# Sharing the slot-attention exponentials between the Vector and Scalar engines

A Trainium2 kernel in raw Bass, reviewed for correctness before it was run.

## The reference

~~~python
import numpy as np
import jax
import jax.numpy as jnp
def _softmax(x, axis=-1):
    return jax.nn.softmax(x, axis=axis)
def _gelu(x):
    return jax.nn.gelu(x, approximate=True)
def _silu(x):
    return jax.nn.silu(x)
def _sigmoid(x):
    return jax.nn.sigmoid(x)
def _layernorm(x, axis=-1, eps=1e-05):
    m = jnp.mean(x, axis=axis, keepdims=True)
    v = jnp.var(x, axis=axis, keepdims=True)
    return (x - m) / jnp.sqrt(v + eps)
def _scatter_add(tgt, idx, src, axis=0):
    return tgt.at[idx].add(src)
def _segment_sum(src, seg, n):
    return jax.ops.segment_sum(src, seg, n)
kernel_name = 'mk_flamingo_gated_d2_seqx_r8_694671'
def setup_inputs(seed: int=0):
    np.random.seed(seed)
    _w = jnp.asarray
    def _rec_inputs():
        import jax
        import jax.numpy as jnp
        _rk = jax.random.key(seed)
        x = -0.0002928 + 1 * jax.random.normal(jax.random.fold_in(_rk, 1), (16, 56, 128), jnp.float32)
        _lenS = 56 - jax.random.randint(jax.random.fold_in(_rk, 7), (16,), 0, max(1, 56 // 4) + 1, jnp.int32)
        _lenS2 = 1500 - jax.random.randint(jax.random.fold_in(_rk, 8), (16,), 0, max(1, 1500 // 4) + 1, jnp.int32)
        _ctx_1024P = jax.random.normal(jax.random.fold_in(_rk, 11), (16, 16, 128), jnp.float32)
        _ctx_1024c = jax.random.dirichlet(jax.random.fold_in(_rk, 511), 0.3 * jnp.ones((16,), jnp.float32), (16, 1500))
        _ctx_1024t = jnp.einsum('bsk,bkd->bsd', _ctx_1024c, _ctx_1024P)
        _ctx_1024t = _ctx_1024t * jax.lax.rsqrt(jnp.mean(jnp.square(_ctx_1024t)) + 1e-12) * 0.953939
        ctx_1024 = -1.52775e-05 + 0.999936 * (_ctx_1024t + 0.3 * jax.random.normal(jax.random.fold_in(_rk, 611), (16, 1500, 128), jnp.float32))
        _validS = jnp.arange(56)[None, :] < _lenS[:, None]
        _validS2 = jnp.arange(1500)[None, :] < _lenS2[:, None]
        _causal = jnp.tril(jnp.ones((56, 56), dtype=bool))
        mask_BxS2_bk0 = jnp.logical_not(jnp.broadcast_to(_validS2[:, :], (16, 1500)))
        mask_BxS_bk0 = jnp.logical_not(jnp.broadcast_to(_validS[:, :], (16, 56)))
        _g = jax.random.normal(jax.random.fold_in(_rk, 9001), (2, 2), jnp.float32)
        _g = jnp.sign(_g) * jnp.maximum(jnp.abs(_g), 1.0) + (_g == 0) * 1.0
        g_xattn = _g[0]
        g_ffn = _g[1]
        return (x, ctx_1024, mask_BxS2_bk0, mask_BxS_bk0, g_xattn, g_ffn)
    x, ctx_1024, mask_BxS2_bk0, mask_BxS_bk0, g_xattn, g_ffn = _rec_inputs()
    def _L0_xattn_setup():
        import jax, jax.numpy as jnp
        import numpy as np
        B, N_TXT, N_IMG, DIM = (8, 64, 512, 128)
        HEADS, DIM_HEAD = (16, 64)
        INNER = HEADS * DIM_HEAD
        key = jax.random.key(seed)
        ks = jax.random.split(key, 8)
        txt = jax.random.normal(ks[0], (B, N_TXT, DIM), dtype=jnp.float32)
        image = jax.random.normal(ks[1], (B, N_IMG, DIM), dtype=jnp.float32)
        kv_mask = jax.random.randint(ks[2], (B, N_IMG), 0, 2).astype(bool)
        q_mask = jax.random.randint(ks[3], (B, N_TXT), 0, 2).astype(bool)
        s = 0.02
        Wq = jax.random.normal(ks[4], (DIM, INNER), dtype=jnp.float32) * s
        Wkv = jax.random.normal(ks[5], (DIM, 2 * INNER), dtype=jnp.float32) * s
        Wout = jax.random.normal(ks[6], (INNER, DIM), dtype=jnp.float32) * s
        bout = jnp.zeros((DIM,), dtype=jnp.float32)
        return {'txt': txt, 'image': image, 'kv_mask': kv_mask, 'q_mask': q_mask, 'Wq': Wq, 'Wkv': Wkv, 'Wout': Wout, 'bout': bout}
    _L0_xattn_all = _L0_xattn_setup()
    _L0_xattn_in = {k: v for k, v in _L0_xattn_all.items() if k in ('Wq', 'Wkv', 'Wout', 'bout')}
    del _L0_xattn_all
    def _L0_ffn_setup():
        import jax, jax.numpy as jnp
        import numpy as np
        from jax import lax
        DIM = 128
        INTER = 64
        N_EXPERTS = 16
        TOPK = 4
        ROUTE_SCALE = 2.5
        VOCAB = 4000
        def _silu_and_mul(gu):
            gate, up = jnp.split(gu, 2, axis=-1)
            return jax.nn.silu(gate) * up
        key = jax.random.key(seed)
        ks = jax.random.split(key, 8)
        x = jax.random.normal(ks[0], (2, 64, DIM), dtype=jnp.float32)
        input_ids = jax.random.randint(ks[1], (2, 64), 0, VOCAB)
        s = 0.02
        gate_w = jax.random.normal(ks[2], (N_EXPERTS, DIM), dtype=jnp.float32) * s
        gate_b = jax.random.normal(ks[3], (N_EXPERTS,), dtype=jnp.float32) * s
        w13 = jax.random.normal(ks[4], (N_EXPERTS, 2 * INTER, DIM), dtype=jnp.float32) * s
        w2 = jax.random.normal(ks[5], (N_EXPERTS, DIM, INTER), dtype=jnp.float32) * s
        w13_s = jax.random.normal(ks[6], (2 * INTER, DIM), dtype=jnp.float32) * s
        w2_s = jax.random.normal(ks[7], (DIM, INTER), dtype=jnp.float32) * s
        return {'x': x, 'input_ids': input_ids, 'gate_w': gate_w, 'gate_b': gate_b, 'w13': w13, 'w2': w2, 'w13_s': w13_s, 'w2_s': w2_s}
    _L0_ffn_all = _L0_ffn_setup()
    _L0_ffn_in = {k: v for k, v in _L0_ffn_all.items() if k in ('input_ids', 'gate_w', 'gate_b', 'w13', 'w2', 'w13_s', 'w2_s')}
    del _L0_ffn_all
    def _L1_xattn_setup():
        import jax, jax.numpy as jnp
        import numpy as np
        D = 128
        NUM_ITERS = 3
        EPS = 1e-06
        SCALE = D ** (-0.5)
        def rmsnorm(x, w, eps=EPS):
            return x * jax.lax.rsqrt(jnp.mean(x * x, axis=-1, keepdims=True) + eps) * w
        def gru_cell(x, h, wih, whh, bih, bhh):
            gx = x @ wih.T + bih
            gh = h @ whh.T + bhh
            xr, xz, xn = jnp.split(gx, 3, axis=-1)
            hr, hz, hn = jnp.split(gh, 3, axis=-1)
            r = jax.nn.sigmoid(xr + hr)
            z = jax.nn.sigmoid(xz + hz)
            n = jnp.tanh(xn + r * hn)
            return (1.0 - z) * n + z * h
        key = jax.random.key(seed)
        ks = jax.random.split(key, 8)
        B, K, M, d = (8, 64, 512, D)
        w_std = d ** (-0.5)
        return {'slots': jax.random.normal(ks[0], (B, K, d), jnp.float32), 'P': jax.random.normal(ks[1], (B, M, d), jnp.float32), 'Wq': jax.random.normal(ks[2], (d, d), jnp.float32) * w_std, 'Wk': jax.random.normal(ks[3], (d, d), jnp.float32) * w_std, 'Wv': jax.random.normal(ks[4], (d, d), jnp.float32) * w_std, 'gru_wih': jax.random.normal(ks[5], (3 * d, d), jnp.float32) * w_std, 'gru_whh': jax.random.normal(ks[6], (3 * d, d), jnp.float32) * w_std, 'gru_bih': jnp.zeros((3 * d,), jnp.float32), 'gru_bhh': jnp.zeros((3 * d,), jnp.float32), 'slot_norm_w': jnp.ones((d,), jnp.float32), 'input_norm_w': jnp.ones((d,), jnp.float32)}
    _L1_xattn_all = _L1_xattn_setup()
    _L1_xattn_in = {k: v for k, v in _L1_xattn_all.items() if k in ('Wq', 'Wk', 'Wv', 'gru_wih', 'gru_whh', 'gru_bih', 'gru_bhh', 'slot_norm_w', 'input_norm_w')}
    del _L1_xattn_all
    def _L1_ffn_setup():
        import jax, jax.numpy as jnp
        import numpy as np
        import math
        E = 32
        K = 2
        CF = 1.2
        D = 128
        F = 512
        key = jax.random.key(seed)
        ks = jax.random.split(key, 7)
        s = 0.02
        return {'x': jax.random.normal(ks[0], (4, 256, D), jnp.float32), 'gate_w': jax.random.normal(ks[1], (D, E), jnp.float32) * s, 'gate_b': jnp.zeros((E,), jnp.float32), 'w1': jax.random.normal(ks[2], (E, D, F), jnp.float32) * s, 'b1': jnp.zeros((E, F), jnp.float32), 'w2': jax.random.normal(ks[3], (E, F, D), jnp.float32) * s, 'b2': jnp.zeros((E, D), jnp.float32)}
    _L1_ffn_all = _L1_ffn_setup()
    _L1_ffn_in = {k: v for k, v in _L1_ffn_all.items() if k in ('gate_w', 'gate_b', 'w1', 'b1', 'w2', 'b2')}
    del _L1_ffn_all
    return {'x': x, 'ctx_1024': ctx_1024, 'mask_BxS2_bk0': mask_BxS2_bk0, 'mask_BxS_bk0': mask_BxS_bk0, 'g_xattn': g_xattn, 'g_ffn': g_ffn, 'L0_xattn_Wq': _L0_xattn_in['Wq'], 'L0_xattn_Wkv': _L0_xattn_in['Wkv'], 'L0_xattn_Wout': _L0_xattn_in['Wout'], 'L0_xattn_bout': _L0_xattn_in['bout'], 'L0_ffn_input_ids': _L0_ffn_in['input_ids'], 'L0_ffn_gate_w': _L0_ffn_in['gate_w'], 'L0_ffn_gate_b': _L0_ffn_in['gate_b'], 'L0_ffn_w13': _L0_ffn_in['w13'], 'L0_ffn_w2': _L0_ffn_in['w2'], 'L0_ffn_w13_s': _L0_ffn_in['w13_s'], 'L0_ffn_w2_s': _L0_ffn_in['w2_s'], 'L1_xattn_Wq': _L1_xattn_in['Wq'], 'L1_xattn_Wk': _L1_xattn_in['Wk'], 'L1_xattn_Wv': _L1_xattn_in['Wv'], 'L1_xattn_gru_wih': _L1_xattn_in['gru_wih'], 'L1_xattn_gru_whh': _L1_xattn_in['gru_whh'], 'L1_xattn_gru_bih': _L1_xattn_in['gru_bih'], 'L1_xattn_gru_bhh': _L1_xattn_in['gru_bhh'], 'L1_xattn_slot_norm_w': _L1_xattn_in['slot_norm_w'], 'L1_xattn_input_norm_w': _L1_xattn_in['input_norm_w'], 'L1_ffn_gate_w': _L1_ffn_in['gate_w'], 'L1_ffn_gate_b': _L1_ffn_in['gate_b'], 'L1_ffn_w1': _L1_ffn_in['w1'], 'L1_ffn_b1': _L1_ffn_in['b1'], 'L1_ffn_w2': _L1_ffn_in['w2'], 'L1_ffn_b2': _L1_ffn_in['b2']}
def reference(x, ctx_1024, mask_BxS2_bk0, mask_BxS_bk0, g_xattn, g_ffn, L0_xattn_Wq, L0_xattn_Wkv, L0_xattn_Wout, L0_xattn_bout, L0_ffn_input_ids, L0_ffn_gate_w, L0_ffn_gate_b, L0_ffn_w13, L0_ffn_w2, L0_ffn_w13_s, L0_ffn_w2_s, L1_xattn_Wq, L1_xattn_Wk, L1_xattn_Wv, L1_xattn_gru_wih, L1_xattn_gru_whh, L1_xattn_gru_bih, L1_xattn_gru_bhh, L1_xattn_slot_norm_w, L1_xattn_input_norm_w, L1_ffn_gate_w, L1_ffn_gate_b, L1_ffn_w1, L1_ffn_b1, L1_ffn_w2, L1_ffn_b2):
    import jax
    import jax.numpy as jnp
    def _L0_xattn_ref(txt, image, kv_mask, q_mask, Wq, Wkv, Wout, bout):
        import jax, jax.numpy as jnp
        import numpy as np
        B, N_TXT, N_IMG, DIM = (8, 64, 512, 128)
        HEADS, DIM_HEAD = (16, 64)
        INNER = HEADS * DIM_HEAD
        h, d = (HEADS, DIM_HEAD)
        scale = d ** (-0.5)
        b, n2, _ = txt.shape
        n1 = image.shape[1]
        q = (txt @ Wq).reshape(b, n2, h, d).transpose(0, 2, 1, 3)
        kv = image @ Wkv
        k, v = jnp.split(kv, 2, axis=-1)
        k = k.reshape(b, n1, h, d).transpose(0, 2, 1, 3)
        v = v.reshape(b, n1, h, d).transpose(0, 2, 1, 3)
        dots = jnp.einsum('bhid,bhjd->bhij', q, k) * scale
        mask_value = -jnp.finfo(dots.dtype).max
        mask = q_mask[:, None, :, None] & kv_mask[:, None, None, :]
        dots = jnp.where(mask, dots, mask_value)
        attn = jax.nn.softmax(dots, axis=-1)
        out = jnp.einsum('bhij,bhjd->bhid', attn, v)
        out = out.transpose(0, 2, 1, 3).reshape(b, n2, h * d)
        return out @ Wout + bout
    def _L0_ffn_ref(x, input_ids, gate_w, gate_b, w13, w2, w13_s, w2_s):
        import jax, jax.numpy as jnp
        import numpy as np
        from jax import lax
        DIM = 128
        INTER = 64
        N_EXPERTS = 16
        TOPK = 4
        ROUTE_SCALE = 2.5
        VOCAB = 4000
        def _silu_and_mul(gu):
            gate, up = jnp.split(gu, 2, axis=-1)
            return jax.nn.silu(gate) * up
        B, S, D = x.shape
        xt = x.reshape(-1, D)
        T = xt.shape[0]
        scores = jax.nn.sigmoid(xt.astype(jnp.float32) @ gate_w.T)
        biased = scores + gate_b
        _, idx = lax.top_k(biased, TOPK)
        w = jnp.take_along_axis(scores, idx, axis=-1)
        w = w / jnp.sum(w, axis=-1, keepdims=True)
        w = w * ROUTE_SCALE
        comb = jnp.zeros((T, N_EXPERTS), jnp.float32)
        comb = comb.at[jnp.arange(T)[:, None], idx].add(w)
        comb = comb.astype(x.dtype)
        def expert_body(y, args):
            w13_e, w2_e, c_e = args
            h = _silu_and_mul(xt @ w13_e.T)
            return (y + c_e[:, None] * (h @ w2_e.T), None)
        y, _ = lax.scan(expert_body, jnp.zeros_like(xt), (w13, w2, comb.T))
        y = y + _silu_and_mul(xt @ w13_s.T) @ w2_s.T
        return y.astype(x.dtype).reshape(B, S, D)
    def _L1_xattn_ref(slots, P, Wq, Wk, Wv, gru_wih, gru_whh, gru_bih, gru_bhh, slot_norm_w, input_norm_w):
        import jax, jax.numpy as jnp
        import numpy as np
        D = 128
        NUM_ITERS = 3
        EPS = 1e-06
        SCALE = D ** (-0.5)
        def rmsnorm(x, w, eps=EPS):
            return x * jax.lax.rsqrt(jnp.mean(x * x, axis=-1, keepdims=True) + eps) * w
        def gru_cell(x, h, wih, whh, bih, bhh):
            gx = x @ wih.T + bih
            gh = h @ whh.T + bhh
            xr, xz, xn = jnp.split(gx, 3, axis=-1)
            hr, hz, hn = jnp.split(gh, 3, axis=-1)
            r = jax.nn.sigmoid(xr + hr)
            z = jax.nn.sigmoid(xz + hz)
            n = jnp.tanh(xn + r * hn)
            return (1.0 - z) * n + z * h
        Pn = rmsnorm(P, input_norm_w)
        k_proj = Pn @ Wk.T
        v_proj = Pn @ Wv.T
        for _ in range(NUM_ITERS):
            sn = rmsnorm(slots, slot_norm_w)
            q_proj = sn @ Wq.T
            scores = jnp.einsum('bkd,bmd->bkm', q_proj, k_proj) * SCALE
            attn = jax.nn.softmax(scores, axis=-2)
            attn = attn / (jnp.sum(attn, axis=-1, keepdims=True) + EPS)
            updates = jnp.einsum('bkm,bmd->bkd', attn, v_proj)
            slots = gru_cell(updates, slots, gru_wih, gru_whh, gru_bih, gru_bhh)
        return slots
    def _L1_ffn_ref(x, gate_w, gate_b, w1, b1, w2, b2):
        import jax, jax.numpy as jnp
        import numpy as np
        import math
        E = 32
        K = 2
        CF = 1.2
        D = 128
        F = 512
        orig_shape = x.shape
        xt = x.reshape(-1, D)
        T = xt.shape[0]
        C = int(math.ceil(T * K / E * CF))
        logits = xt @ gate_w + gate_b
        probs = jax.nn.softmax(logits, axis=-1)
        top_w, top_i = jax.lax.top_k(probs, K)
        w = top_w / jnp.sum(top_w, axis=-1, keepdims=True)
        flat_e = top_i.reshape(-1)
        oh = jax.nn.one_hot(flat_e, E, dtype=jnp.int32)
        pos_all = jnp.cumsum(oh, axis=0) - 1
        pos = jnp.take_along_axis(pos_all, flat_e[:, None], axis=1)[:, 0]
        valid = pos < C
        pos_d = jnp.where(valid, pos, C)
        x_rep = jnp.repeat(xt, K, axis=0)
        xe = jnp.zeros((E, C, D), x.dtype).at[flat_e, pos_d].add(x_rep, mode='drop')
        he = jax.nn.gelu(jnp.einsum('ecd,edf->ecf', xe, w1) + b1[:, None, :], approximate=False)
        ye = jnp.einsum('ecf,efd->ecd', he, w2) + b2[:, None, :]
        y_flat = ye[flat_e, jnp.minimum(pos, C - 1)] * valid[:, None].astype(x.dtype)
        y = (y_flat.reshape(T, K, D) * w[..., None]).sum(axis=1)
        return y.reshape(orig_shape)
    x = x + jnp.tanh(g_xattn[0]) * _L0_xattn_ref(_layernorm(x, axis=-1), ctx_1024, mask_BxS2_bk0, mask_BxS_bk0, L0_xattn_Wq, L0_xattn_Wkv, L0_xattn_Wout, L0_xattn_bout)
    x = x + jnp.tanh(g_ffn[0]) * _L0_ffn_ref(_layernorm(x, axis=-1), L0_ffn_input_ids, L0_ffn_gate_w, L0_ffn_gate_b, L0_ffn_w13, L0_ffn_w2, L0_ffn_w13_s, L0_ffn_w2_s)
    x = x + jnp.tanh(g_xattn[1]) * _L1_xattn_ref(_layernorm(x, axis=-1), ctx_1024, L1_xattn_Wq, L1_xattn_Wk, L1_xattn_Wv, L1_xattn_gru_wih, L1_xattn_gru_whh, L1_xattn_gru_bih, L1_xattn_gru_bhh, L1_xattn_slot_norm_w, L1_xattn_input_norm_w)
    x = x + jnp.tanh(g_ffn[1]) * _L1_ffn_ref(_layernorm(x, axis=-1), L1_ffn_gate_w, L1_ffn_gate_b, L1_ffn_w1, L1_ffn_b1, L1_ffn_w2, L1_ffn_b2)
    return x
_drawn_inputs = setup_inputs
def setup_inputs(seed=0):
    import zlib
    import numpy as np
    out = dict(_drawn_inputs(seed))
    spreads = {'g_ffn': (-1.0, 0.6),
     'L0_xattn_bout': (0.0, 0.1),
     'L1_xattn_gru_bih': (0.0, 0.376),
     'L1_xattn_gru_bhh': (0.0, 0.587),
     'L1_xattn_slot_norm_w': (1.0, 0.6),
     'L1_xattn_input_norm_w': (1.0, 0.6),
     'L1_ffn_gate_b': (0.0, 0.1),
     'L1_ffn_b1': (0.0, 0.627),
     'L1_ffn_b2': (0.0, 0.453)}
    factors = {'L0_xattn_Wq': 24.594,
     'L0_ffn_gate_w': 8.0,
     'L0_ffn_gate_b': 8.0,
     'L0_ffn_w13': 8.0,
     'L0_ffn_w2': 8.0,
     'L0_ffn_w13_s': 8.0,
     'L0_ffn_w2_s': 8.0,
     'L1_ffn_w1': 5.038}
    for name, (base, spread) in spreads.items():
        noise = np.random.default_rng([zlib.crc32(name.encode()), seed]).standard_normal(out[name].shape)
        drawn = base * np.exp(spread * noise) if base else spread * noise
        out[name] = jnp.asarray(drawn.astype(out[name].dtype))
    for name, factor in factors.items():
        out[name] = (out[name] * factor).astype(out[name].dtype)
    return out
~~~

## The kernel before

This version passed the check below.

Parts that the change does not touch are left out, as marked.

~~~python
from contextlib import ExitStack
import concourse.bass as bass
from concourse import mybir
F32 = mybir.dt.float32
BF16 = mybir.dt.bfloat16
I32 = mybir.dt.int32
U32 = mybir.dt.uint32
U8 = mybir.dt.uint8
ALU = mybir.AluOpType
ACT = mybir.ActivationFunctionType
AX = mybir.AxisListType
B, S, D, M = 16, 56, 128, 1500
T = B * S
HALF = T // 2
NT = T // 128
H, DH = 16, 64
QT = 128 // H
TILES = S // QT
BT = B * TILES
KB, KN = 4, M // 4
KP, KC = 125, 3
ITEMS = BT * KB
BIG = 1e30
NOTHING = BT
UNUSED = BT + 1
KEY_BUFS = 4
AHEAD = 2
E0, F0, TOP0, ROUTE = 16, 64, 4, 2.5
PAIRS = E0 // 2
PARTS = 96
FFN0 = 2 * (PAIRS + 1)
HH_BUFS = 6
FIRST_UP = 7
CP, CC = 125, 12
GB = 8
GROUPS = B // GB
TWO = GB // 2
QS = 2 * S
ITERS = 3
STEPS = 2
CH = CC // 2
UNITS = TWO * ITERS
LAST = GROUPS * UNITS - 1
KW = 129
WIDE = 96
COL = 64
AW = CH * S + COL - S
SS = D
SQ = D + 8
E1, F1, TOP1, CAP = 32, 512, 2, 68
FC = F1 // 128
SLOTS = E1 * CAP
ST = SLOTS // 128
YC = (ST + 3) // 4
TRASH = SLOTS
EARLY = 8
HBANK = (0, 1, 4)
XBANK = (5, 7, 5, 5, 5)
def build_program(nc, t):
    with ExitStack() as ctx:
        def sb(name, shape, dt=F32):
            return ctx.enter_context(nc.sbuf_tensor(name, shape, dt))
        def sem(name):
            return ctx.enter_context(nc.semaphore(name))
        mean_w = sb("mean_w", [128, 128])
        ones = sb("ones", [128, 128])
        ones_b = sb("ones_b", [128, 128], BF16)
        Gq = sb("Gq", [128, 128])
        ident = sb("ident", [128, 128])
        before = sb("before", [128, 128])
        before_b = sb("before_b", [128, 128], BF16)
        iota_e = sb("iota_e", [128, E1])
        eps_ln = sb("eps_ln", [128, 1])
        eps_rms = sb("eps_rms", [128, 1])
        mean_rows = sb("mean_rows", [B, 128])
        gates_in = sb("gates_in", [128, 4])
        gates = sb("gates", [128, 4])
        bout = sb("bout", [128, 1])
        xT = sb("xT", [128, T])
        xln = sb("xln", [128, T])
        ln_tiles = sb("ln_tiles", [128, 3 * T])
        cen, sq, rstd = (ln_tiles[:, k * T:(k + 1) * T] for k in range(3))
        ln_s = sb("ln_s", [128, NT])
        folded = sb("folded", [128, 2 * H * 128])
        G = folded[:, 0:H * 128].rearrange("p (h j) -> p h j", h=H)
        MO = folded[:, H * 128:].rearrange("p (h j) -> p h j", h=H)
        MS = sb("MS", [128, 128])
        ymean = sb("ymean", [128, B])
        meanT = sb("meanT", [128, B])
        sumsq = sb("sumsq", [CP, B, CC])
        rms = sb("rms", [CP, B, CC])
        rkey = sb("rkey", [CP, B, CC])
        qm8 = sb("qm8", [BT, QT], U8)
        keepq = sb("keepq", [BT, QT])
        act_q = sb("act_q", [BT, 1])
        act_k = sb("act_k", [BT, KB])
        any_k = sb("any_k", [BT, 1])
        active = sb("active", [BT, KB])
        prefix = sb("prefix", [BT, KB])
        rowsum = sb("rowsum", [BT, 1])
        rank = sb("rank", [BT, KB])
        firstc = sb("firstc", [BT, KB])
        lastc = sb("lastc", [BT, KB])
        bstep = sb("bstep", [BT, TILES - 1])
        bidx = sb("bidx", [BT, 1])
        btidx = sb("btidx", [BT, 1])
        lists_w = sb("lists_w", [BT, KB, 4], BF16)
        first_w = sb("first_w", [BT, KB, 128], BF16)
        item_n = sb("item_n", [1, 2], I32)
        m_run = sb("m_run", [128, 1])
        l_run = sb("l_run", [128, 1])
        l_inv = sb("l_inv", [128, 1])
        m_before = sb("m_before", [128, 2])
        m_block = sb("m_block", [128, 2])
        m_minus = sb("m_minus", [128, 2])
        gate_bout = sb("gate_bout", [128, 1])
        gw0 = sb("gw0", [128, E0])
        gb0 = sb("gb0", [128, E0])
# ... lines 119 to 141 left out
        wkey = sb("wkey", [128, 1])
        nb = sb("nb", [CP, 2, CC])
        sm = sb("sm", [CP, 2, CC])
        rs = sb("rs", [CP, 2, CC])
        zr = sb("zr", [128, 1])
        gw1 = sb("gw1", [128, E1])
# ... lines 148 to 184 left out
        km8 = carve(376, "early").bitcast(U8)
        key_sel = carve(B * B, "early")[:CP, :].rearrange("p (b j) -> p b j", b=B)
        keep_d = carve(BT * QT, "work")
        not_first = carve(ITEMS + AHEAD, "work")
# ... lines 189 to 194 left out
        P = [carve(KN, "work") for _ in range(2)]
        PT = carve(KC * 128, "work").rearrange("p (c r) -> p c r", c=KC)
# ... lines 197 to 213 left out
        A = A_all.rearrange("p (u a h w) -> p u a h w", u=2, a=2, h=2)
        def shares_of(u, a):
            return A[:CP, u, a, :, 0:CH * S].rearrange("p h (c s) -> p h c s", c=CH)
        UnN = carve(128, "work")
        pair_rows = ident[:, :].rearrange("p (i q) -> p i q", i=2)[:, :, 0:S]
# ... lines 219 to 237 left out
        ps = ctx.enter_context(nc.psum_tensor("ps", [128, 8, 512], F32))
# ... lines 239 to 269 left out
        fold_sum = sem("fold_sum")
        key_sq = sem("key_sq")
        key_ss = sem("key_ss")
        key_add = sem("key_add")
        key_add3 = sem("key_add3")
        key_sum = sem("key_sum")
        mean_mm = sem("mean_mm")
        mean_ev = sem("mean_ev")
        ymean_mm = sem("ymean_mm")
        rk_sd = sem("rk_sd")
        rk_ok = sem("rk_ok")
        qa_mm = sem("qa_mm")
        qa_ev = sem("qa_ev")
        plan = sem("plan")
        plan_rs = sem("plan_rs")
        plan_rank = sem("plan_rank")
        plan_hot = sem("plan_hot")
        plan_list = sem("plan_list")
        items_ok = sem("items_ok")
        q_tile = sem("q_tile")
        s_mm = sem("s_mm")
        s_max = sem("s_max")
        m_prev = sem("m_prev")
        m_new = sem("m_new")
        m_neg = sem("m_neg")
        p_exp = sem("p_exp")
        pt_mm = sem("pt_mm")
        pt_ev = sem("pt_ev")
        o_mm = sem("o_mm")
        l_ok = sem("l_ok")
        acc_ok = sem("acc_ok")
        rl_ok = sem("rl_ok")
        on_ok = sem("on_ok")
        ot_mm = sem("ot_mm")
        ot_ev = sem("ot_ev")
        y_mm = sem("y_mm")
        pair_ok = sem("pair_ok")
        y_keep = sem("y_keep")
        keep_mm = sem("keep_mm")
        lg0_mm = sem("lg0_mm")
        sc0_ok = sem("sc0_ok")
        rt0 = sem("rt0")
        comb_ok = sem("comb_ok")
        combT_mm = sem("combT_mm")
        combT_ok = sem("combT_ok")
        e0_mm = sem("e0_mm")
        e0_share = sem("e0_share")
        e0_act = sem("e0_act")
        e0_up = sem("e0_up")
        e0_h = sem("e0_h")
        e0_y = sem("e0_y")
        g1_mm = sem("g1_mm")
        g1_ev = sem("g1_ev")
        hb_ok = sem("hb_ok")
        a_pad = sem("a_pad")
        key_col = sem("key_col")
        sl_ok = sem("sl_ok")
        sq_ok = sem("sq_ok")
        cell = sem("cell")
        cell_last = sem("cell_last")
        q_proj = sem("q_proj")
        q_eps = sem("q_eps")
        q_pow = sem("q_pow")
        q_sn = sem("q_sn")
        q_mm = sem("q_mm")
        q_ok = sem("q_ok")
        a_mm = sem("a_mm")
        a_max = sem("a_max")
        a_neg = sem("a_neg")
        a_exp = sem("a_exp")
        a_sum = sem("a_sum")
        a_rec = sem("a_rec")
        a_w = sem("a_w")
        a_att = sem("a_att")
        u_mm = sem("u_mm")
        z_add = sem("z_add")
        z_rec = sem("z_rec")
        un_ok = sem("un_ok")
        ut_mm = sem("ut_mm")
        u_ok = sem("u_ok")
        hn_ok = sem("hn_ok")
        gate_mm = sem("gate_mm")
        gru_t = sem("gru_t")
        gru_v = sem("gru_v")
        gru_n = sem("gru_n")
        lg1_mm = sem("lg1_mm")
        rt1 = sem("rt1")
        rt1_exp = sem("rt1_exp")
        rt1_hot = sem("rt1_hot")
        pos_mm = sem("pos_mm")
        slot_ok = sem("slot_ok")
        tok_mm = sem("tok_mm")
        tok_ev = sem("tok_ev")
        xe_mm = sem("xe_mm")
        xe_ev = sem("xe_ev")
        h_mm = sem("h_mm")
        h_b = sem("h_b")
        h_ok = sem("h_ok")
        ye_mm = sem("ye_mm")
        ye_ok = sem("ye_ok")
        yt_mm = sem("yt_mm")
        yt_ev = sem("yt_ev")
        out_s = sem("out_s")
        xe_dram = t["xe_scratch"]
        ys_dram = t["ys_scratch"]
        block = ctx.enter_context(nc.Block())
        def half(h):
            return slice(h * HALF, (h + 1) * HALF)
        def bcast(ap, n):
            return ap.unsqueeze(len(ap.shape)).to_broadcast([*ap.shape, n])
        def by_tile(ap):
            return ap.rearrange("p (b t q) -> p t b q", t=TILES, q=QT)
        def over_tiles(ap):
            return ap.unsqueeze(1).to_broadcast([ap.shape[0], NT, ap.shape[1]])
        def phases(eng, phase):
            for g in range(GROUPS):
                for c in (0, 1):
                    phase(g, c, g * UNITS + c)
                with eng.Fori(0, 2) as it:
                    for c in range(2, 6):
                        phase(g, c, eng.snap(it * TWO + (g * UNITS + c)))
                for c in (UNITS - 2, UNITS - 1):
                    phase(g, c, g * UNITS + c)
            for c in (0, 1):
                phase(GROUPS, c, GROUPS * UNITS + c)
        def unit(g, c, ahead):
            u = c + ahead
            there = 0 <= g * UNITS + u < GROUPS * UNITS
            return (g + u // UNITS, u % TWO, u % 2) if there else None
        def cell_ends(g, c):
            return g > 0 or c > 1
        def leaves(c):
            return c < 2 or c >= UNITS - 2
        def renews(g, c):
            return g < GROUPS and (c < UNITS - 2 or g + 1 < GROUPS)
        def later(v, first):
            return not isinstance(v, int) or v >= first
        def pair(g, p):
            return slice((g * TWO + p) * QS, (g * TWO + p + 1) * QS)
        def slot_rows_after(c):
            return (min((c + 1) * 512, SLOTS) - 1) // (4 * CAP) * 4 + 3
# ... lines 411 to 413 left out
        def _(sp):
# ... lines 415 to 458 left out
            for g in range(GROUPS):
                for s in range(GB):
                    if g:
                        sp.wait_ge(u_mm, (g * UNITS - TWO + s // 2 + 1) * STEPS)
                    sp.dma_start(keys[:, s, :, 0:128], ctx_b[g * GB + s].rearrange("p (c d) -> p c d", c=CC)).then_inc(ld_keys[s], 16)
                    sp.dma_start(keysT[:, s, :], t["ctxT"][g * GB + s]).then_inc(ld_keys[s], 16)
            sp.wait_ge(u_mm, GROUPS * UNITS * STEPS)
            for e in range(0, E1 - EARLY, 4):
                sp.dma_start(late_w[:, e:e + 4, :], t["w12"][:, EARLY + e:EARLY + e + 4, :]).then_inc(ld_late[e // 4], 16)
# ... lines 468 to 479 left out
        def _(gp):
# ... lines 481 to 520 left out
            with gp.Fori(0, B // KEY_BUFS) as i:
                for k in range(KEY_BUFS):
                    gp.wait_ge(ld_mctx[k], i * 16 + 16)
                    gp.wait_ge(key_add3, i * KEY_BUFS + (k + 1))
                    gp.tensor_tensor(padd6[:CP, :], mctx[k][:CP, 0:CC // 2 * 128], mctx[k][:CP, CC // 2 * 128:], ALU.add).then_inc(key_add, 1)
                    gp.wait_ge(key_add, i * KEY_BUFS + (k + 1))
                    gp.wait_ge(key_sum, i * KEY_BUFS + (k + 1))
                    gp.tensor_tensor(padd[k % 2][:CP, :], padd6[:CP, 0:CC // 4 * 128], padd6[:CP, CC // 4 * 128:], ALU.add).then_inc(key_add3, 1)
            gp.wait_ge(key_sq, B)
            gp.wait_ge(key_sum, B + 2)
# ... lines 531 to 559 left out
            def key_rms(g, p):
                for s in (2 * p, 2 * p + 1):
                    if g:
                        gp.wait_ge(u_mm, (g * UNITS - TWO + p + 1) * STEPS)
                    gp.tensor_copy(keys[:CP, s, :, 128:KW], rms[:, g * GB + s, :].unsqueeze(2)).then_inc(key_col, 1)
            def squares(x, p, a):
                if later(x, 2):
                    gp.wait_ge(q_proj, x - 1)
                gp.tensor_tensor(slot_sq[:, a, :], slots_x[:, p, :], slots_x[:, p, :], ALU.mult).then_inc(sq_ok, 1)
# ... lines 569 to 595 left out
            def weigh(to, w, a):
                g, p, u = to
                b, n = g * GB + 2 * p + a, w * 2 + a
                gp.wait_ge(a_rec, n + 1)
                gp.tensor_tensor(rs[:, a, :], rs[:, a, :], rkey[:, b, :], ALU.mult).then_inc(a_w, 1)
                gp.wait_ge(a_w, n + 1)
                for h in range(2):
                    gp.tensor_tensor(shares_of(u, a)[:, h], shares_of(u, a)[:, h], bcast(rs[:, a, h * CH:(h + 1) * CH], S),
                                     ALU.mult).then_inc(a_att, 1)
            gp.wait_ge(ln_out, 6)
# ... lines 606 to 646 left out
        def _(act):
# ... lines 648 to 656 left out
            def squares(i, k, b):
                act.wait_ge(ld_mctx[k], i * 16 + 16)
                act.wait_ge(key_ss, b + 1)
                act.activation(msq[k % 2][:CP, :], mctx[k][:CP, :], ACT.Square).then_inc(key_sq, 1)
            for k in range(2):
                squares(0, k, k)
            for f in range(2):
                for q in range(4):
                    act.wait_ge(fold_mm, 4 * f + q + 1)
                    dst = (G, MO)[f].rearrange("p (m a) j -> p a m j", a=2)[:, q % 2, 4 * (q // 2):4 * (q // 2) + 4, :]
                    act.activation(dst, ps[:, 4 + q, :].rearrange("p (m j) -> p m j", m=4), ACT.Copy, scale=(DH ** -0.5 if f == 0 else 1.0)).then_inc(fold_ev, 1)
            def head_queries(b):
                for h in range(2):
                    act.wait_ge(qa_mm, b * 2 + (h + 1))
                    act.copy(tilesT[:, bass.ds(b, 1), half(h)], ps[:, h, 0:HALF].unsqueeze(1)).then_inc(qa_ev, 1)
            with act.Fori(0, B // KEY_BUFS - 1) as i:
                for k in range(KEY_BUFS):
                    head_queries(i * KEY_BUFS + k)
                    squares(i + (k + 2) // KEY_BUFS, (k + 2) % KEY_BUFS, i * KEY_BUFS + (k + 2))
            for b in range(B - KEY_BUFS, B):
                head_queries(b)
                if b + 2 < B:
                    squares((b + 2) // KEY_BUFS, (b + 2) % KEY_BUFS, b + 2)
            act.wait_ge(ld_small, 16 * SMALL)
            act.activation(gates[:, :], gates_in[:, :], ACT.Tanh).then_inc(gates_ok, 1)
            def probabilities(j, k):
                act.wait_ge(m_neg, j + 1)
                act.activation(rescale[:, bass.ds(j, 1)], m_before[:, k:k + 1], ACT.Exp, bias=m_minus[:, k:k + 1])
                act.activation(P[k], ps[:, k, 0:KN], ACT.Exp, bias=m_minus[:, k:k + 1],
                               accum_out=l_block[:, bass.ds(j, 1)]).then_inc(p_exp, 1)
            def keep_result(j):
                dst = act.value_load(item_dst[0:1, bass.ds(j, 1)], min_val=0, max_val=UNUSED)
                act.wait_ge(ot_mm, j + 1)
                act.copy(tilesT[:, :, bass.ds(dst * QT, QT)], ps[:, 4, 0:128].rearrange("p (h q) -> p h q", h=H)).then_inc(ot_ev, 1)
            def load_rows(j, k):
                blk = act.value_load(item_blk[0:1, bass.ds(j, 1)], min_val=0, max_val=B * KB - 1)
                act.dma_start(ictx[k], t["ctx_blk"][bass.ds(blk, 1), :, :].rearrange("a p (c d) -> (a p) c d", c=KC)).then_inc(ld_item[k], 16)
            act.wait_ge(items_ok, 1)
            n = act.value_load(item_n[0:1, 0:1], min_val=1, max_val=ITEMS)
            load_rows(0, 0)
            for k in range(AHEAD):
                probabilities(k, k)
            with act.Fori(0, (n + 1) // 2) as i:
                for k in range(2):
                    j = act.snap(i * 2 + k)
                    act.wait_ge(pt_mm, j + 1)
                    act.wait_ge(o_mm, j + 2)
                    act.copy(PT[:KP].rearrange("p c r -> p (c r)"), ps[:KP, 2, 0:KC * 128]).then_inc(pt_ev, 1)
                    load_rows(j + 1, 1 - k)
                    probabilities(j + AHEAD, k)
                    keep_result(j)
            keep_result(act.snap((n + 1) // 2 * 2))
            act.wait_ge(key_ss, B + 2)
            act.activation(rms[:, :, :], sumsq[:, :, :], ACT.Sqrt, bias=eps_rms[:CP, :], scale=1.0 / D).then_inc(rk_sd, 1)
            ln(1)
            act.wait_ge(lg0_mm, 1)
            act.activation(sc0[:, :, :].rearrange("p n e -> p (n e)"), ps[:, 4, 0:NT * E0], ACT.Sigmoid).then_inc(sc0_ok, 1)
            for j in range(FFN0):
                p = F0 if j < 2 else 128
                act.wait_ge(e0_mm, j + 1)
                if j >= 2:
                    act.wait_ge(e0_up, j - 1)
                act.activation(sg[j % 2][:p, :], ps[:p, 2 * (j % 2), 0:HALF], ACT.Silu).then_inc(e0_act, 1)
            act.wait_ge(g1_mm, 2)
            act.activation(Gq[:, :], ps[:, 6, 0:128], ACT.Copy, scale=wslot[:, 0:1]).then_inc(g1_ev, 1)
            act.copy(F1w[:, :], ps[:, 7, 0:3 * D]).then_inc(g1_ev, 1)
            ln(2)
            def exponentials(to, w, a, h):
                g, p, u = to
                b, n = g * GB + 2 * p + a, w * 2 + a
                if h == 0:
                    act.wait_ge(a_neg, n + 1)
                    if later(w, 2):
                        act.wait_ge(u_mm, (w - 1) * 2)
                for c in range(CH):
                    q = h * CH + c
                    i = act.activation(shares_of(u, a)[:, h, c, :], ps[:CP, 2 + 2 * a + h, c * S:(c + 1) * S], ACT.Exp,
                                       bias=nb[:, a, q:q + 1], scale=rkey[:, b, q:q + 1])
                if h == 1:
                    i.then_inc(a_exp, 1)
            def gates_of(w):
                act.wait_ge(gate_mm, w + 1)
                act.activation(rt, ps[:, 0, 0:QS], ACT.Tanh, bias=hb[:, 0:1], scale=0.5).then_inc(gru_t, 1)
                act.activation(zt, ps[:, 0, QS:2 * QS], ACT.Tanh, bias=hb[:, 1:2], scale=0.5).then_inc(gru_t, 1)
            def candidate_of(w):
                act.wait_ge(gru_v, w * 3 + 3)
                if later(w, 1):
                    act.wait_ge(cell, w * 4)
                act.activation(nt, tmp, ACT.Tanh, bias=bih[:, 2:3]).then_inc(gru_n, 1)
            act.wait_ge(a_pad, 1)
            def phase(g, c, v_):
                now, old = unit(g, c, 0), unit(g, c, -2)
                if now:
                    exponentials(now, v_, 0, 0)
                if old:
                    gates_of(v_ - 2)
                if now:
                    exponentials(now, v_, 0, 1)
                    exponentials(now, v_, 1, 0)
                if old:
                    candidate_of(v_ - 2)
                if now:
                    exponentials(now, v_, 1, 1)
            phases(act, phase)
            ln(3)
            act.wait_ge(rt1, 3)
            act.activation(pr, lg, ACT.Exp).then_inc(rt1_exp, 1)
            for c in range(4):
                act.wait_ge(tok_mm, c + 1)
                j0, j1 = ((0, 4), (4, NT))[c % 2]
                dst = (xtok, rtok)[c // 2][:, j0:j1, :].rearrange("p n d -> p (n d)")
                act.copy(dst, ps[:, 4 + c, 0:(j1 - j0) * 128]).then_inc(tok_ev, 1)
            def expert_rows(c):
                w = min(512, SLOTS - 512 * c)
                act.wait_ge(xe_mm, c + 1)
                act.copy(xeT[:, 512 * c:512 * c + w], ps[:, XBANK[c], 0:w]).then_inc(xe_ev, 1)
            expert_rows(0)
            expert_rows(1)
            def slot_rows(c):
                j0, j1 = 4 * c, min(4 * c + 4, ST)
                act.wait_ge(yt_mm, c + 1)
                act.copy(ysr[:, j0:j1, :].rearrange("p n d -> p (n d)"), ps[:, 6 + c % 2, 0:(j1 - j0) * 128]).then_inc(yt_ev, 1)
            for e in range(E1):
                act.wait_ge(h_b, e + 1)
                if e >= 2:
                    act.wait_ge(ye_mm, e - 1)
                act.activation(hT[e % 2][:, 0:FC * CAP], hx[e % 2].rearrange("p c n -> p (c n)"), ACT.Gelu).then_inc(h_ok, 1)
                for c in range(2, YC):
                    if expert_rows_after(c) + 1 == e:
                        expert_rows(c)
                for c in range(YC):
                    if slot_rows_after(c) + 4 == e:
                        slot_rows(c)
            for c in range(YC):
                if slot_rows_after(c) + 4 >= E1:
                    slot_rows(c)
        @block.vector
        def _(v):
            def ln(k):
                for h in range(2):
                    v.wait_ge(ln_mean, 2 * k + h + 1)
                    v.tensor_tensor(cen[:, half(h)], xT[:, half(h)], ps[:, h, 0:HALF], ALU.subtract).then_inc(ln_cent, 1)
                v.wait_ge(ln_sd, k + 1)
                v.reciprocal(ln_s[:, :], ln_s[:, :]).then_inc(ln_rec, 1)
                v.wait_ge(ln_rec, k + 1)
                diag = rstd.rearrange("p (n d) -> p n d", n=NT)
                for j0, j1 in ((0, 4), (4, NT)):
                    v.tensor_tensor(diag[:, j0:j1, :], ident[:, :].unsqueeze(1).to_broadcast([128, j1 - j0, 128]),
                                    bcast(ln_s[:, j0:j1], 128), ALU.mult).then_inc(ln_diag, 1)
                for h in range(2):
# ... lines 807 to 827 left out
            def key_squares(b, k):
                v.wait_ge(key_sq, b + 1)
                v.tensor_reduce(sumsq[:, bass.ds(b, 1), :], msq[k][:CP, :].rearrange("p (a c d) -> p a c d", a=1, d=D),
                                AX.X, ALU.add).then_inc(key_ss, 1)
            for b in range(2):
# ... lines 833 to 952 left out
            v.sem_inc(x_new, 2)
            ln(1)
            def ffn0_up(j):
                p = F0 if j < 2 else 128
                v.wait_ge(e0_act, j + 1)
                if j >= HH_BUFS:
                    v.wait_ge(e0_y, j - HH_BUFS + 1)
                v.tensor_tensor(hh[j % HH_BUFS][:p, :], sg[j % 2][:p, :], ps[:p, 2 * (j % 2) + 1, 0:HALF], ALU.mult).then_inc(e0_up, 1)
            def ffn0_share(j):
                v.wait_ge(e0_up, j + 1)
                v.wait_ge(e0_share, j - 1)
                v.tensor_tensor(hh[j % HH_BUFS], hh[j % HH_BUFS], ps[:, 6 + j % 2, 0:HALF], ALU.mult).then_inc(e0_h, 1)
            step = chain(rt0)
            v.wait_ge(sc0_ok, 1)
            step(v.tensor_tensor(bi0[:, :, :], sc0[:, :, :], over_tiles(gb0[:, :]), ALU.add))
            for j in range(NT):
                step(v.max(top8[:, j, :], bi0[:, j, :]), wait=j == NT - 1)
            for j in range(NT):
                step(v.max_index(idx8[:, j, :], top8[:, j, :], bi0[:, j, :]), wait=j == NT - 1)
            step(v.tensor_copy(idxf[:, :, :], idx8[:, :, :]))
            step(v.tensor_tensor(msk[:, :, :], over_tiles(iota_e[:, 0:E0]), bcast(idxf[:, :, 0], E0), ALU.is_equal))
            for k in range(1, TOP0):
                step(v.tensor_tensor(hot[:, :, :], over_tiles(iota_e[:, 0:E0]), bcast(idxf[:, :, k], E0), ALU.is_equal))
                step(v.tensor_tensor(msk[:, :, :], msk[:, :, :], hot[:, :, :], ALU.add))
                ffn0_up(k - 1)
            step(v.tensor_tensor(msk[:, :, :], msk[:, :, :], sc0[:, :, :], ALU.mult))
            step(v.tensor_reduce(den[:, :], msk[:, :, :], AX.X, ALU.add))
            step(v.reciprocal(den[:, :], den[:, :]))
            step(v.tensor_scalar(den[:, :], den[:, :], ROUTE, None, ALU.mult))
            ffn0_up(3)
            step(v.tensor_tensor(msk[:, :, :], msk[:, :, :], bcast(den[:, :], E0), ALU.mult))
            v.wait_ge(pair_ok, 6)
            for r in range(0, PARTS, 32):
                step(v.tensor_copy(parts[:, :, r:r + E0], msk[:, :, :]))
                if r + 32 < PARTS:
                    step(v.tensor_tensor(msk[:, :, :], msk[:, :, :], parts[:, :, r:r + E0], ALU.subtract))
                if r == 32:
                    ffn0_up(4)
            v.sem_inc(comb_ok, 1)
            for j in range(5, FIRST_UP):
                ffn0_up(j)
            v.wait_ge(combT_mm, 1)
            for h in range(2):
                v.tensor_copy(combT[:PARTS, half(h)], ps[:PARTS, 6 + h, 0:HALF]).then_inc(combT_ok, 1)
            for j in range(2, FFN0):
                ffn0_share(j)
                if j + FIRST_UP - 2 < FFN0:
                    ffn0_up(j + FIRST_UP - 2)
                if j == 9:
                    v.wait_ge(rk_sd, 1)
                    v.reciprocal(rkey[:, :, :], rms[:, :, :]).then_inc(rk_ok, 1)
            v.wait_ge(e0_y, FFN0)
            for h in range(2):
                v.scalar_tensor_tensor(xT[:, half(h)], ps[:, 4 + h, 0:HALF], gates[:, 2:3], xT[:, half(h)],
                                       ALU.mult, ALU.add).then_inc(x_new, 1)
            v.wait_ge(x_new, 4)
            ln(2)
            v.wait_ge(rk_ok, 1)
            v.wait_ge(ln_out, 6)
            v.wait_ge(hb_ok, 2)
            def maxima(to, w, a):
                g, p, u = to
                b, n = g * GB + 2 * p + a, w * 2 + a
                mx = ps[:CP, 2 + 2 * a, 400:400 + CC]
                v.wait_ge(a_mm, n + 1)
                v.tensor_reduce(mx.rearrange("p (h c) -> p h c", h=2),
                                ps[:CP, 2 + 2 * a:4 + 2 * a, 0:CH * S].rearrange("p h (c s) -> p h c s", s=S),
                                AX.X, ALU.max).then_inc(a_max, 1)
                v.wait_ge(a_max, n + 1)
                v.scalar_tensor_tensor(nb[:, a, :], mx, -1.0, rkey[:, b, :], ALU.mult, ALU.mult).then_inc(a_neg, 1)
            def attention(to, w, a):
                g, p, u = to
                n = w * 2 + a
                v.wait_ge(a_exp, n + 1)
                v.tensor_reduce(sm[:, a, :].rearrange("p (h c) -> p h c", h=2), shares_of(u, a), AX.X, ALU.add).then_inc(a_sum, 1)
                v.wait_ge(a_sum, n + 1)
                if later(w, 1):
                    v.wait_ge(a_att, n * 2 - 2)
                v.reciprocal(rs[:, a, :], sm[:, a, :]).then_inc(a_rec, 1)
            def update(w):
                v.wait_ge(u_mm, w * 2 + 2)
                v.tensor_scalar(zr[:, :], ps[:, 6, 128:KW], 1e-6, None, ALU.add).then_inc(z_add, 1)
                v.wait_ge(z_add, w + 1)
                v.reciprocal(zr[:, :], zr[:, :]).then_inc(z_rec, 1)
                v.wait_ge(z_rec, w + 1)
                v.tensor_scalar(UnN, ps[:, 6, 0:128], zr[:, :], None, ALU.mult).then_inc(un_ok, 1)
            def gru_inputs(w):
                v.wait_ge(ut_mm, w + 1)
                v.tensor_scalar(Un, ps[:, 1, 0:QS], wkey[:, 0:1], None, ALU.mult).then_inc(u_ok, 1)
                v.tensor_scalar(hn, ps[:, 1, QS:2 * QS], bhh[:, 2:3], None, ALU.add).then_inc(hn_ok, 1)
            def gru_candidate(w):
                v.wait_ge(hn_ok, w + 1)
                v.wait_ge(gru_t, w * 2 + 2)
                if later(w, 1):
                    v.wait_ge(cell, w * 4)
                v.tensor_scalar(z1, zt, -0.5, 0.5, ALU.mult, ALU.add).then_inc(gru_v, 1)
                v.scalar_tensor_tensor(tmp, rt, 1.0, hn, ALU.add, ALU.mult).then_inc(gru_v, 1)
                v.wait_ge(gru_v, w * 3 + 2)
                v.scalar_tensor_tensor(tmp, tmp, 0.5, ps[:, 1, 0:QS], ALU.mult, ALU.add).then_inc(gru_v, 1)
            def slot_mean(x, a):
                v.wait_ge(q_proj, x + 1)
                if later(x, 2):
                    v.wait_ge(q_pow, x - 1)
                v.tensor_scalar(ss[:, a:a + 1], ps[:QS, 7, SS:SS + 1], 1e-6 * D, None, ALU.add).then_inc(q_eps, 1)
            def slot_norm(x, a):
                v.wait_ge(q_pow, x + 1)
                v.tensor_scalar(Pn[:QS, :], ps[:QS, 7, 0:128], rq[:, a:a + 1], None, ALU.mult).then_inc(q_sn, 1)
            def queries(x, p):
                v.wait_ge(q_mm, x + 1)
                v.tensor_scalar(qT[:, p, :], ps[:, 7, SQ:SQ + QS], wkey[:, 0:1], None, ALU.mult).then_inc(q_ok, 1)
            v.wait_ge(a_pad, 1)
            slot_mean(0, 0)
            slot_norm(0, 0)
            queries(0, 0)
            slot_mean(1, 1)
            maxima((0, 0, 0), 0, 0)
            def phase(g, c, v_):
                now, following, last, old = unit(g, c, 0), unit(g, c, 1), unit(g, c, -1), unit(g, c, -2)
                if last:
                    attention(last, v_ - 1, 1)
                if following:
                    slot_norm(v_ + 1, (c + 1) % 2)
                if now:
                    maxima(now, v_, 1)
                if following:
                    queries(v_ + 1, following[1])
                if old:
                    gru_candidate(v_ - 2)
                if now:
                    attention(now, v_, 0)
                if last:
                    update(v_ - 1)
                if following:
                    maxima(following, v_ + 1, 0)
                if last:
                    gru_inputs(v_ - 1)
                if renews(g, c):
                    slot_mean(v_ + 2, c % 2)
            phases(v, phase)
            v.wait_ge(x_new, 4 + TWO * GROUPS)
            ln(3)
# ... lines 1094 to 1151 left out
        def _(pe):
# ... lines 1153 to 1181 left out
            for b in range(B):
                pe.wait_ge(key_add3, b + 2)
                pe.matmul(ps[:B, 3, 0:CC // 4 * 128], key_sel[:, b, :], padd[b % 2][:CP, :],
                          start=(b == 0), stop=(b == B - 1), skip_group_check=True).then_inc(key_sum, 1)
                for h in range(2):
# ... lines 1187 to 1315 left out
            def scores(to, w, a):
# ... lines 1317 to 1319 left out
                pe.wait_ge(ld_keys[s], (g + 1) * 32)
                if later(w, 1):
                    pe.wait_ge(a_exp, n - 1)
                for q in range(CC):
                    h, c = divmod(q, CH)
                    for r0, r1 in ((0, COL), (COL, CP)):
                        mm = pe.matmul(ps[r0:r1, 2 + 2 * a + h, c * S:(c + 1) * S],
                                       keysT[:, s, q * CP + r0:q * CP + r1],
                                       qT[:, p, a * S:(a + 1) * S], start=True, stop=True)
                mm.then_inc(a_mm, 1)
            def update(to, w):
                g, p, u = to
                for h in range(2):
                    pe.wait_ge(a_att, w * 4 + (3 + h))
                    if h == 0:
                        pe.wait_ge(key_col, g * GB + 2 * p + 2)
                        if later(w, 1):
                            pe.wait_ge(un_ok, w)
                    for c in range(CH):
                        for i in range(2):
                            mm = pe.matmul(ps[i * COL:(i + 1) * COL, 6, 0:KW], A[:CP, u, i, h, c * S:c * S + COL],
                                           keys[:CP, 2 * p + i, h * CH + c, :],
                                           start=(h == 0 and c == 0), stop=(h == 1 and c == CH - 1), skip_group_check=True)
                    mm.then_inc(u_mm, 1)
            def in_halves(bank, c0, n, w, x, **flags):
                for r0 in (0, COL):
                    mm = pe.matmul(ps[r0:r0 + COL, bank, c0:c0 + n], w[:, r0:r0 + COL], x, skip_group_check=True, **flags)
                return mm
            def gru_start(w, p):
                if later(w, 1):
                    pe.wait_ge(gru_v, w * 3)
                pe.wait_ge(un_ok, w + 1)
# ... lines 1352 to 1361 left out
            def slot_proj(x, p, a):
                pe.wait_ge(sq_ok, x + 1)
                if later(x, 1):
                    pe.wait_ge(q_ok, x)
                for r0, r1 in ((0, COL), (COL, QS)):
# ... lines 1367 to 1470 left out
SMALL = 20
CONSTS = 28
PLAN_LISTS = 38
Y_KEEP = 4
def kernel(**inputs):
# ... lines 1476 to 1487 left out
    arrays = {
        "xT": a["x"].reshape(T, D).T,
        "ctx": padded(ctx.reshape(B, CP, CC * D)),
        "ctxT": ctx.reshape(B, CP, CC, D).transpose(0, 3, 2, 1).reshape(B, D, M),
        "ctx_blk": padded(ctx.reshape(B * KB, KP, KC * D)),
        "ctxT_blk": ctx.reshape(B * KB, KP, KC, D).transpose(0, 3, 2, 1).reshape(B * KB, D, KN),
# ... lines 1494 to 1527 left out
    tensors = {k: nc.dram_tensor(f"in_{k}", v.shape, U8 if v.dtype == bool else _mybir.dt.from_np(v.dtype),
                                 kind="ExternalInput").ap()
               for k, v in arrays.items()}
    tensors["xe_scratch"] = nc.dram_tensor("xe_scratch", (SLOTS + TOP1 * T, D), _mybir.dt.float32).ap()
    tensors["ys_scratch"] = nc.dram_tensor("ys_scratch", (SLOTS, D), _mybir.dt.float32).ap()
    tensors["out"] = nc.dram_tensor("out_x", (T, D), _mybir.dt.float32, kind="ExternalOutput").ap()
# ... lines 1534 to 1537 left out
~~~

## The change

The slot-attention phase spends twelve short Exp activations per image on the Scalar engine, each with its own per-partition scale and bias. The change gives the last `BYV = 3` chunks of the second half to the Vector engine. It applies the scale and the negated maximum with `tensor_scalar`, straight from PSUM into the share buffer. The Scalar engine then finishes those three chunks with one wider in-place Exp, ordered by a new semaphore `a_lin`, so it issues ten instructions instead of twelve.

~~~diff
--- before.py
+++ after.py
@@ -44,8 +44,9 @@
 KW = 129
 WIDE = 96
 COL = 64
 AW = CH * S + COL - S
+BYV = 3
 SS = D
 SQ = D + 8
 E1, F1, TOP1, CAP = 32, 512, 2, 68
 FC = F1 // 128
@@ -336,8 +337,9 @@
         a_mm = sem("a_mm")
         a_max = sem("a_max")
         a_neg = sem("a_neg")
         a_exp = sem("a_exp")
+        a_lin = sem("a_lin")
         a_sum = sem("a_sum")
         a_rec = sem("a_rec")
         a_w = sem("a_w")
         a_att = sem("a_att")
@@ -727,14 +729,15 @@
                 if h == 0:
                     act.wait_ge(a_neg, n + 1)
                     if later(w, 2):
                         act.wait_ge(u_mm, (w - 1) * 2)
-                for c in range(CH):
+                for c in range(CH - BYV * h):
                     q = h * CH + c
                     i = act.activation(shares_of(u, a)[:, h, c, :], ps[:CP, 2 + 2 * a + h, c * S:(c + 1) * S], ACT.Exp,
                                        bias=nb[:, a, q:q + 1], scale=rkey[:, b, q:q + 1])
                 if h == 1:
-                    i.then_inc(a_exp, 1)
+                    act.wait_ge(a_lin, n + 1)
+                    act.activation(shares_of(u, a)[:, 1, CH - BYV:, :], shares_of(u, a)[:, 1, CH - BYV:, :], ACT.Exp).then_inc(a_exp, 1)
             def gates_of(w):
                 act.wait_ge(gate_mm, w + 1)
                 act.activation(rt, ps[:, 0, 0:QS], ACT.Tanh, bias=hb[:, 0:1], scale=0.5).then_inc(gru_t, 1)
                 act.activation(zt, ps[:, 0, QS:2 * QS], ACT.Tanh, bias=hb[:, 1:2], scale=0.5).then_inc(gru_t, 1)
@@ -1019,8 +1022,15 @@
                                 ps[:CP, 2 + 2 * a:4 + 2 * a, 0:CH * S].rearrange("p h (c s) -> p h c s", s=S),
                                 AX.X, ALU.max).then_inc(a_max, 1)
                 v.wait_ge(a_max, n + 1)
                 v.scalar_tensor_tensor(nb[:, a, :], mx, -1.0, rkey[:, b, :], ALU.mult, ALU.mult).then_inc(a_neg, 1)
+                v.wait_ge(a_neg, n + 1)
+                if later(w, 2):
+                    v.wait_ge(u_mm, (w - 1) * 2)
+                for c in range(CH - BYV, CH):
+                    lin = v.tensor_scalar(shares_of(u, a)[:, 1, c, :], ps[:CP, 3 + 2 * a, c * S:(c + 1) * S],
+                                          rkey[:, b, CH + c:CH + c + 1], nb[:, a, CH + c:CH + c + 1], ALU.mult, ALU.add)
+                lin.then_inc(a_lin, 1)
             def attention(to, w, a):
                 g, p, u = to
                 n = w * 2 + a
                 v.wait_ge(a_exp, n + 1)
~~~

## The check

The check is the build for the chip, then a run in the instruction-level simulator with its race detector on. The run must end, and the outputs must be finite and agree with the reference within bounds. The ways it can end:

A. it passes
B. a data race: two accesses to the same memory (SBUF, PSUM or DRAM) that nothing orders, a PSUM bank conflict among them
C. a semaphore race: a wait that different increments can meet, or an increment or clear that is not ordered with a wait and can change what the wait sees
D. deadlock or hang: instructions wait on each other for ever, whether the build finds the cycle, the simulator stops, or the run times out
E. NaN or inf turns up in an output or on the way
F. wrong values: finite, but they differ from the reference by more than the check allows
G. a read of memory that was never written or still holds another tile's data, or an access out of bounds
H. the build refuses the kernel: no space, an operand or instruction that the hardware rules do not allow, or a check of the builder such as low-precision accumulation
I. the chip stops the program with an error

## The review, before the run

**PSUM banks 3 and 5 (least trust).** For h = 1 the scores of image `a` lie in bank `3 + 2*a`.
- After the change Vector reads columns 168:336 of that bank: `ps[:CP, 3 + 2 * a, c * S:(c + 1) * S]` for c = 3..5. It starts after its own `v.wait_ge(a_neg, n + 1)`.
- Scalar reads columns 0:168 of the same bank and partitions in `for c in range(CH - BYV * h)`. Its only gate is `act.wait_ge(a_neg, n + 1)`, taken at h = 0.
- `act.wait_ge(a_lin, n + 1)` stands after those three activations, so it orders only the final Exp.
- `a_neg` releases both engines, and nothing orders Vector's three reads against Scalar's three. Before the change, every Vector access to these banks ended before `a_neg`.

The columns are disjoint and both sides only read, so no bytes race. The Trainium skill's PSUM page, however, says that ScalarE and VectorE on one bank and quadrant at the same time raise PSUM_COLLISION, reads against reads included.

By time they probably miss each other. Vector needs about 3 × (120 + 56)/0.96 ≈ 550 ns, while Scalar first runs six h = 0 activations on bank `2 + 2*a`, over 1 µs. That is timing, not an order. A detector that works from semaphores and treats a bank as one resource would report it. A detector that asks for a write or a real overlap would not. Putting the `a_lin` wait ahead of the h = 1 loop would close it.

**PE rewriting those banks.** `scores` waits `a_exp` ≥ n − 1, the same image slot one unit earlier. The last Exp raises `a_exp` after waiting on `a_lin`, so Vector's PSUM reads are covered. Safe.

**Share buffer A.** Unit w uses slot u = w % 2.
- Its previous user is `update(w-2)` on PE, finished at `u_mm` = (w−1)·2, which is what the new Vector wait asks.
- GpSimd's `weigh` precedes through `a_att`.
- PE's 64-wide reads stay within one half (280 + 64 = 344 = `AW`).
- Vector waits `a_pad` before the first write, and the prologue skips the `u_mm` wait correctly for w < 2.

Safe.

**In-place Exp.** Chunks 3..5 are written by Vector, then read and rewritten by Scalar after `a_lin`. One increment on the last of three in-order Vector instructions covers them. `attention` waits `a_exp`, raised by the last Scalar instruction. Safe.

**nb.** The `tensor_scalar` bias reads what the preceding instruction wrote, and the new `a_neg` wait covers that same-engine hazard. The next overwrite follows `a_mm`, which follows `a_exp`. Safe.

**Counts.** `maxima` runs once per (w, a), so `a_lin` reaches n + 1 = 2w + a + 1, exactly the awaited value. Vector is the only incrementer, and nothing clears it. Safe.

**Deadlock.**
- In phase v, `maxima(following, v_ + 1, 0)` needs `u_mm` ≥ 2v. `update(v_ - 1)` just above it already waited for 2v.
- `maxima(now, v_, 1)` needs 2v − 2, met in the previous phase.
- `a_lin` follows `a_neg` with no other unmet wait.

No cycle.

**Build.** The scalars are `[CP, 1]` fp32 SBUF columns of one dtype, with one PSUM tensor input. The output is contiguous 56-element rows, and the Exp covers [125, 3, 56]. About 103 semaphores are visible; the rest are in omitted lines, and one more should fit. Safe as far as shown.

**Numerics.** Vector computes the same scale·x − max in fp32, with two roundings instead of one. The argument is at most about zero, so Exp cannot overflow. All three chunks are written before they are read. No NaN, and no meaningful drift.

Everything closes on a line of code except the unordered sharing of bank `3 + 2*a`.

Chances: A 0.41, B 0.51, C 0.01, D 0.02, E 0.01, F 0.01, G 0.01, H 0.015, I 0.005.

Forecast: B.

## The result

The version failed with a data race.

~~~text
PsumBankConflict: PSUM bank conflict (core 0): Activation READ(ps) and the earlier DVE READ(ps) both use PSUM bank 3, partitions 0-31, and nothing orders them: the earlier instruction is DVE instruction #353 and engine Activation is only synchronized with DVE instructions through #350. Two engines may not access one 2048-byte PSUM bank within the same 32-partition quadrant at the same time, reads included and whether or not their bytes overlap (here partitions 0-124 on DVE and 0-124 on Activation): the bank is one single-ported RAM per partition and the hardware does not arbitrate. On trn2 the NEFF runs to completion and NRT reports TRAINIUM_NC_ERROR_TYPE_PSUM_COLLISION (NRT_EXEC_COMPLETED_WITH_ERR, code 1004), a colliding read can return corrupted data and a colliding Activation or DVE write is mostly dropped; measured for every pairing of a PE write, an Activation read or write and a DVE read or write in one block, clean across quadrants and across banks. Order the two with a semaphore wait, or put them on different banks. (neuron-cc's scheduler fences such pairs, in a pass concourse does not run; Tile serializes the accesses to each PSUM bank.)
Prior Instruction I-3104 : DVE TensorScalarPtr out=[dt.float32@work_set+624:[[5824, 125], [1, 56]]] in=[dt.float32@ps_set+1816:[[4096, 125], [1, 56]], dt.float32@rkey_set+11:[[192, 125], [1, 1]], dt.float32@nb_set+11:[[24, 125], [1, 1]]] op0=AluOpType.mult reverse0=False op1=AluOpType.add reverse1=False apply_transpose=False is_tensor_scalar_addr=False is_scalar_tensor_tensor=False is_tensor_tensor_scan=False negate_second_output=False  update:S[a_lin]++1
Current Instruction I-1758 : ACT Activation out=[dt.float32@work_set+344:[[5824, 125], [1, 56]]] in=[dt.float32@ps_set+1536:[[4096, 125], [1, 56]], dt.float32@nb_set+6:[[24, 125], [1, 1]], dt.float32@rkey_set+6:[[192, 125], [1, 1]], 0] func=ActivationFunctionType.Exp 
~~~

## The repair

A later version passed the same check. Against the failing version:

~~~diff
--- before.py
+++ after.py
@@ -724,24 +724,25 @@
             act.copy(F1w[:, :], ps[:, 7, 0:3 * D]).then_inc(g1_ev, 1)
             ln(2)
             def exponentials(to, w, a, h):
                 g, p, u = to
                 b, n = g * GB + 2 * p + a, w * 2 + a
                 if h == 0:
                     act.wait_ge(a_neg, n + 1)
                     if later(w, 2):
                         act.wait_ge(u_mm, (w - 1) * 2)
+                if h == 1:
+                    act.wait_ge(a_lin, n + 1)
                 for c in range(CH - BYV * h):
                     q = h * CH + c
                     i = act.activation(shares_of(u, a)[:, h, c, :], ps[:CP, 2 + 2 * a + h, c * S:(c + 1) * S], ACT.Exp,
                                        bias=nb[:, a, q:q + 1], scale=rkey[:, b, q:q + 1])
                 if h == 1:
-                    act.wait_ge(a_lin, n + 1)
                     act.activation(shares_of(u, a)[:, 1, CH - BYV:, :], shares_of(u, a)[:, 1, CH - BYV:, :], ACT.Exp).then_inc(a_exp, 1)
             def gates_of(w):
                 act.wait_ge(gate_mm, w + 1)
                 act.activation(rt, ps[:, 0, 0:QS], ACT.Tanh, bias=hb[:, 0:1], scale=0.5).then_inc(gru_t, 1)
                 act.activation(zt, ps[:, 0, QS:2 * QS], ACT.Tanh, bias=hb[:, 1:2], scale=0.5).then_inc(gru_t, 1)
             def candidate_of(w):
                 act.wait_ge(gru_v, w * 3 + 3)
                 if later(w, 1):
                     act.wait_ge(cell, w * 4)
~~~

## Which parts matter

Each of these was run through the same check:

- only the part of the repair at lines 733 to 733 (from `for c in range(CH - BYV * h):`) of the failing version: passed the check
- only the part of the repair at lines 738 to 738 (from `act.wait_ge(a_lin, n + 1)`) of the failing version: failed with a data race, as before

## Why

**The fault.** Two engines read one PSUM bank with no order between them. The failing version added Vector reads of the scores in `maxima`:

`lin = v.tensor_scalar(shares_of(u, a)[:, 1, c, :], ps[:CP, 3 + 2 * a, c * S:(c + 1) * S],`

They run for c = 3, 4, 5 after `v.wait_ge(a_neg, n + 1)`. On the Scalar engine, `exponentials` with h = 1 still reads chunks 0, 1, 2 of the same bank, `ps[:CP, 2 + 2 * a + h, c * S:(c + 1) * S]`. In units 0 and 1, where `old` is empty, its only gate on those Vector reads is `act.wait_ge(a_neg, n + 1)`, taken at h = 0. The new `act.wait_ge(a_lin, n + 1)` stood after those activations and held back only the in-place Exp. So `a_neg` releases both engines, and in those units nothing orders the later reads. From unit 2 on, `candidate_of(v_ - 2)` stands before the a = 1, h = 1 activations and waits for a `gru_v` that Vector raises after `maxima(now, v_, 1)`, so bank 5 is ordered there.

**The message, matched to the code.**
- The DVE instruction reads `ps_set+1816`. Bank 3 starts at 3 × 512 = 1536, and 1816 − 1536 = 280 = 5 × 56, which is chunk c = 5 with a = 0.
- Its scalars `rkey_set+11` and `nb_set+11` give CH + c = 11 for image 0. It carries `update:S[a_lin]++1`, so it is the last of the three.
- The Activation reads `ps_set+1536` with `nb_set+6`, so q = 6: h = 1, c = 0, the first Scalar read of bank 3.
- The outputs are 624 − 344 = 280 words apart, again five chunks of 56, so the written bytes are disjoint.
- Activation is synchronized through #350, and the conflicting instruction is #353. That fits `a_neg` being raised by the `scalar_tensor_tensor` at #350, with the three `tensor_scalar` instructions as #351 to #353.

Both operands cover partitions 0-124, so the accesses share a bank and quadrants. Disjoint columns and the absence of a PSUM write do not matter under the rule the message states.

Before the change, Vector's last access to these banks for an image came no later than the instruction that raises `a_neg`. One wait was then enough.

**The repair.** It adds `act.wait_ge(a_lin, n + 1)` under `if h == 1:` ahead of the activation loop, and deletes the later copy.
- The insertion alone (line 733) passed. The semaphore sits on the last of three in-order Vector reads, so Scalar enters bank `3 + 2*a` only once they have completed. This is a real ordering and cures the fault.
- The deletion alone (line 738) failed with a data race as before. It adds no order for the bank, and it takes away the wait that ordered the in-place Exp behind Vector's writes. With the insertion in place that wait is redundant, so the deletion is tidying.

The moved wait need not cost much. Scalar can still run six h = 0 activations on bank `2 + 2*a` while Vector reads the other bank. No timing was shown.

**Not settled.**
- The message reports missing order, not times, so it does not show whether the two reads ever overlap.
- It names bank 3. The same code with a = 1 leaves bank 5 unordered in units 0 and 1, but no message was shown for it.
- Image 0 is the first of its group and is visited in three units (0, 4 and 8). The message does not say which one raised the error. Unit 0 is the likely one: in units 4 and 8 `gates_of(v_ - 2)` stands before the a = 0, h = 1 activations and waits for `gate_mm`, which probably follows the `u_ok` that Vector raises after those reads. The PE lines that would show this are left out.

## On a chip

The checker's objection is a real chip rule: the Trainium skill's PSUM page records that a ScalarE read and a VectorE read of one bank and quadrant at the same time raise PSUM_COLLISION, end the run with status 1004 and return wrong data. Harm needs an actual overlap in time. Nothing shown tells whether that occurs here, since Scalar first runs six activations on another bank.

## The review in hindsight

The review named the fault, the engines, the banks and the letter. The step that decided it was asking what each engine had waited for at its first touch of bank `3 + 2*a`: "`a_neg` releases both engines, and nothing orders Vector's three reads against Scalar's three." That holds in units 0 and 1, which is enough for the fault; it is too broad for bank 5 from unit 2 on, where `candidate_of` waits for a later Vector instruction. It also saw that the `a_lin` wait stood too late, and proposed moving it ahead of the h = 1 loop, which is what the repair does.

One weakness is real. It left 0.41 on passing because of a latency estimate, about 550 ns against over 1 µs, and a doubt whether a read-read pair counts. The page it cited already says "reads against reads included", and a gap in expected time is not an order. With no semaphore between the two reads, the code gave little support for a chance that high.

## What to carry to other kernels

When work on a PSUM tile is split between two engines, check order by bank and 32-partition quadrant, not by bytes: two reads of disjoint columns in one bank and quadrant, by different engines, still need an order through semaphores, direct or by way of other waits. A wait that protects the handed-over SBUF data may stand too late to protect the bank. Check that it stands before the second engine's first access to that bank and that its increment follows the first engine's last one, and do not count expected timing as an order. Check the first passes of a pipelined loop separately, since waits that order the later passes may be missing there.
